# Issue of the three FFN weight loads, split between the constants phase and the ternary quantisation phase

A Trainium2 kernel in raw Bass, reviewed for correctness before it was run.

## The reference

~~~python
import numpy as np
import jax
import jax.numpy as jnp
def _softmax(x, axis=-1):
    return jax.nn.softmax(x, axis=axis)
def _gelu(x):
    return jax.nn.gelu(x, approximate=True)
def _silu(x):
    return jax.nn.silu(x)
def _sigmoid(x):
    return jax.nn.sigmoid(x)
def _layernorm(x, axis=-1, eps=1e-05):
    m = jnp.mean(x, axis=axis, keepdims=True)
    v = jnp.var(x, axis=axis, keepdims=True)
    return (x - m) / jnp.sqrt(v + eps)
def _scatter_add(tgt, idx, src, axis=0):
    return tgt.at[idx].add(src)
def _segment_sum(src, seg, n):
    return jax.ops.segment_sum(src, seg, n)
kernel_name = 'mk_xattn_ffn_d1_seqx_r2_94c7ef'
def setup_inputs(seed: int=0):
    np.random.seed(seed)
    _w = jnp.asarray
    def _rec_inputs():
        import jax
        import jax.numpy as jnp
        _rk = jax.random.key(seed)
        x = -0.0002928 + 1 * jax.random.normal(jax.random.fold_in(_rk, 1), (16, 224, 512), jnp.float32)
        _lenS = 224 - jax.random.randint(jax.random.fold_in(_rk, 7), (16,), 0, max(1, 224 // 4) + 1, jnp.int32)
        _lenS2 = 750 - jax.random.randint(jax.random.fold_in(_rk, 8), (16,), 0, max(1, 750 // 4) + 1, jnp.int32)
        _ctx_1024P = jax.random.normal(jax.random.fold_in(_rk, 11), (16, 16, 512), jnp.float32)
        _ctx_1024c = jax.random.dirichlet(jax.random.fold_in(_rk, 511), 0.3 * jnp.ones((16,), jnp.float32), (16, 750))
        _ctx_1024t = jnp.einsum('bsk,bkd->bsd', _ctx_1024c, _ctx_1024P)
        _ctx_1024t = _ctx_1024t * jax.lax.rsqrt(jnp.mean(jnp.square(_ctx_1024t)) + 1e-12) * 0.953939
        ctx_1024 = 4.13588e-05 + 0.999923 * (_ctx_1024t + 0.3 * jax.random.normal(jax.random.fold_in(_rk, 611), (16, 750, 512), jnp.float32))
        _validS = jnp.arange(224)[None, :] < _lenS[:, None]
        _validS2 = jnp.arange(750)[None, :] < _lenS2[:, None]
        _causal = jnp.tril(jnp.ones((224, 224), dtype=bool))
        mask_BxS2_ik0 = jnp.where(jnp.broadcast_to(_validS2[:, :], (16, 750)), 0, 1).astype(jnp.int32)
        return (x, ctx_1024, mask_BxS2_ik0)
    x, ctx_1024, mask_BxS2_ik0 = _rec_inputs()
    def _L0_xattn_setup():
        import jax, jax.numpy as jnp
        import numpy as np
        H = 512
        NH = 16
        HD = H // NH
        key = jax.random.key(seed)
        ks = jax.random.split(key, 12)
        inp = {'query': jax.random.normal(ks[0], (4, 512, H), dtype=jnp.float32), 'key': jax.random.normal(ks[1], (4, 1024, H), dtype=jnp.float32), 'value': jax.random.normal(ks[2], (4, 1024, H), dtype=jnp.float32), 'key_padding_mask': jax.random.randint(ks[3], (4, 1024), 0, 2, dtype=jnp.int32), 'Wq': jax.random.normal(ks[4], (H, H), dtype=jnp.float32) * (1.0 / np.sqrt(H)), 'bq': jnp.zeros((H,), dtype=jnp.float32), 'Wk': jax.random.normal(ks[5], (H, H), dtype=jnp.float32) * (1.0 / np.sqrt(H)), 'bk': jnp.zeros((H,), dtype=jnp.float32), 'Wv': jax.random.normal(ks[6], (H, H), dtype=jnp.float32) * (1.0 / np.sqrt(H)), 'bv': jnp.zeros((H,), dtype=jnp.float32), 'Wo': jax.random.normal(ks[7], (H, H), dtype=jnp.float32) * (1.0 / np.sqrt(H)), 'bo': jnp.zeros((H,), dtype=jnp.float32)}
        return inp
    _L0_xattn_all = _L0_xattn_setup()
    _L0_xattn_in = {k: v for k, v in _L0_xattn_all.items() if k in ('Wq', 'bq', 'Wk', 'bk', 'Wv', 'bv', 'Wo', 'bo')}
    del _L0_xattn_all
    def _L0_ffn_setup():
        import jax, jax.numpy as jnp
        import numpy as np
        HIDDEN = 512
        INNER = 2048
        def _weight_quant(w):
            scale = 1.0 / jnp.clip(jnp.mean(jnp.abs(w)), 1e-05)
            wq = jnp.clip(jnp.round(w * scale), -1.0, 1.0) / scale
            return w + jax.lax.stop_gradient(wq - w)
        def _act_quant(x):
            scale = 127.0 / jnp.clip(jnp.max(jnp.abs(x), axis=-1, keepdims=True), 1e-05)
            xq = jnp.clip(jnp.round(x * scale), -128.0, 127.0) / scale
            return x + jax.lax.stop_gradient(xq - x)
        def _bitlinear(x, w):
            return jnp.einsum('bsi,oi->bso', _act_quant(x), _weight_quant(w))
        key = jax.random.key(seed)
        k0, k1, k2, k3 = jax.random.split(key, 4)
        x = jax.random.normal(k0, (4, 1024, HIDDEN), dtype=jnp.float32)
        w_gate = jax.random.normal(k1, (INNER, HIDDEN), dtype=jnp.float32) / np.sqrt(HIDDEN)
        w_up = jax.random.normal(k2, (INNER, HIDDEN), dtype=jnp.float32) / np.sqrt(HIDDEN)
        w_down = jax.random.normal(k3, (HIDDEN, INNER), dtype=jnp.float32) / np.sqrt(INNER)
        return {'x': x, 'w_gate': w_gate, 'w_up': w_up, 'w_down': w_down}
    _L0_ffn_all = _L0_ffn_setup()
    _L0_ffn_in = {k: v for k, v in _L0_ffn_all.items() if k in ('w_gate', 'w_up', 'w_down')}
    del _L0_ffn_all
    return {'x': x, 'ctx_1024': ctx_1024, 'mask_BxS2_ik0': mask_BxS2_ik0, 'L0_xattn_Wq': _L0_xattn_in['Wq'], 'L0_xattn_bq': _L0_xattn_in['bq'], 'L0_xattn_Wk': _L0_xattn_in['Wk'], 'L0_xattn_bk': _L0_xattn_in['bk'], 'L0_xattn_Wv': _L0_xattn_in['Wv'], 'L0_xattn_bv': _L0_xattn_in['bv'], 'L0_xattn_Wo': _L0_xattn_in['Wo'], 'L0_xattn_bo': _L0_xattn_in['bo'], 'L0_ffn_w_gate': _L0_ffn_in['w_gate'], 'L0_ffn_w_up': _L0_ffn_in['w_up'], 'L0_ffn_w_down': _L0_ffn_in['w_down']}
def reference(x, ctx_1024, mask_BxS2_ik0, L0_xattn_Wq, L0_xattn_bq, L0_xattn_Wk, L0_xattn_bk, L0_xattn_Wv, L0_xattn_bv, L0_xattn_Wo, L0_xattn_bo, L0_ffn_w_gate, L0_ffn_w_up, L0_ffn_w_down):
    import jax
    import jax.numpy as jnp
    def _L0_xattn_ref(query, key, value, key_padding_mask, Wq, bq, Wk, bk, Wv, bv, Wo, bo):
        import jax, jax.numpy as jnp
        import numpy as np
        H = 512
        NH = 16
        HD = H // NH
        B, Sq, _ = query.shape
        Sk = key.shape[1]
        scaling = HD ** (-0.5)
        q = (query @ Wq + bq).reshape(B, Sq, NH, HD).transpose(0, 2, 1, 3)
        k = (key @ Wk + bk).reshape(B, Sk, NH, HD).transpose(0, 2, 1, 3)
        v = (value @ Wv + bv).reshape(B, Sk, NH, HD).transpose(0, 2, 1, 3)
        scores = jnp.einsum('bhqd,bhkd->bhqk', q, k) * scaling
        scores = jnp.where((key_padding_mask == 0)[:, None, None, :], -jnp.inf, scores)
        attn = jax.nn.softmax(scores, axis=-1)
        out = jnp.einsum('bhqk,bhkd->bhqd', attn, v)
        out = out.transpose(0, 2, 1, 3).reshape(B, Sq, H)
        return out @ Wo + bo
    def _L0_ffn_ref(x, w_gate, w_up, w_down):
        import jax, jax.numpy as jnp
        import numpy as np
        HIDDEN = 512
        INNER = 2048
        def _weight_quant(w):
            scale = 1.0 / jnp.clip(jnp.mean(jnp.abs(w)), 1e-05)
            wq = jnp.clip(jnp.round(w * scale), -1.0, 1.0) / scale
            return w + jax.lax.stop_gradient(wq - w)
        def _act_quant(x):
            scale = 127.0 / jnp.clip(jnp.max(jnp.abs(x), axis=-1, keepdims=True), 1e-05)
            xq = jnp.clip(jnp.round(x * scale), -128.0, 127.0) / scale
            return x + jax.lax.stop_gradient(xq - x)
        def _bitlinear(x, w):
            return jnp.einsum('bsi,oi->bso', _act_quant(x), _weight_quant(w))
        gate = jax.nn.silu(_bitlinear(x, w_gate))
        up = _bitlinear(x, w_up)
        return _bitlinear(gate * up, w_down)
    x = x + _L0_xattn_ref(_layernorm(x, axis=-1), ctx_1024, ctx_1024, mask_BxS2_ik0, L0_xattn_Wq, L0_xattn_bq, L0_xattn_Wk, L0_xattn_bk, L0_xattn_Wv, L0_xattn_bv, L0_xattn_Wo, L0_xattn_bo)
    x = x + _L0_ffn_ref(_layernorm(x, axis=-1), L0_ffn_w_gate, L0_ffn_w_up, L0_ffn_w_down)
    return x
_drawn_inputs = setup_inputs
def setup_inputs(seed=0):
    import zlib
    import numpy as np
    out = dict(_drawn_inputs(seed))
    spreads = {'L0_xattn_bq': (0.0, 0.347),
     'L0_xattn_bk': (0.0, 0.8),
     'L0_xattn_bv': (0.0, 0.1),
     'L0_xattn_bo': (0.0, 0.1)}
    factors = {}
    for name, (base, spread) in spreads.items():
        noise = np.random.default_rng([zlib.crc32(name.encode()), seed]).standard_normal(out[name].shape)
        drawn = base * np.exp(spread * noise) if base else spread * noise
        out[name] = jnp.asarray(drawn.astype(out[name].dtype))
    for name, factor in factors.items():
        out[name] = (out[name] * factor).astype(out[name].dtype)
    return out
~~~

## The kernel before

This version passed the check below.

Parts that the change does not touch are left out, as marked.

~~~python
from contextlib import ExitStack
import concourse.bass as bass
from concourse import mybir
ALU = mybir.AluOpType
ACT = mybir.ActivationFunctionType
AX = mybir.AxisListType
F32 = mybir.dt.float32
F32R = mybir.dt.float32r
BF16 = mybir.dt.bfloat16
FP16 = mybir.dt.float16
I32 = mybir.dt.int32
P = 128
B, SQ, SK, H = 16, 224, 750, 512
NH, HD = 16, 32
INNER = 2048
KC = H // P
TOK = B * SQ
TILES = TOK // P
QT = SQ // 2
WIN = 192
CH = WIN // 2
STARTS = [SK - WIN, SK - 2 * WIN, SK - 3 * WIN, 0]
OVERLAP = 4 * WIN - SK
NWIN = len(STARTS)
UH = NH // 2
UNITS = B * NH // UH
RING = 4
VC = HD + 1
VP = 3 * VC
OP = 3 * HD + 3
ROWS = 3 * HD
AUG = ROWS + 3
FULL = 256
SCALE = HD ** -0.5
MASKED = -(2.0 ** 100)
MAGIC = 12582912.0
EPS = 1e-5
NBLK = INNER // 512
IC = INNER // P
FREE = INNER * H // P
FFN_WEIGHTS = ("gate", "up", "down")
def at_least(eng, sem, value):
    if not isinstance(value, int) or value > 0:
        eng.wait_ge(sem, value)
def consts_phase(nc, c, d, raw, raw_loaded):
    with ExitStack() as ctx:
        sb = lambda n, s, t: ctx.enter_context(nc.sbuf_tensor(n, s, t))
        sem = lambda n: ctx.enter_context(nc.semaphore(n))
        zeros = sb("zeros", [P, P], F32)
        mask_i = sb("mask_i", [B, SK], I32)
        mask_f = sb("mask_f", [B, SK], F32)
        mask_w = sb("mask_w", [B, NWIN, WIN], F32)
        mbias = sb("mbias", [B, NWIN, WIN], F32R)
        bvo_col = sb("bvo_col", [P, KC], F32)
        early = sb("early", [B, 1], F32)
        early1 = sb("early1", [1, 1], F32)
        wo_raw = sb("wo_raw", [P, KC, H], F32)
        bo_row = sb("bo_row", [1, H], F32)
        bvo = sb("bvo", [1, H], F32)
        pm = ctx.enter_context(nc.psum_tensor("pm", [CH, NWIN * 2 * B], F32))
        pe_flag = ctx.enter_context(nc.psum_tensor("pe_flag", [1, B], F32))
        pbo = ctx.enter_context(nc.psum_tensor("pbo", [P, H], F32))
        loaded, zeroed, ident_ready = sem("c_loaded"), sem("c_zeroed"), sem("c_ident")
        chain, turned, row_ready, added = sem("c_chain"), sem("c_turned"), sem("c_row"), sem("c_added")
        spread, stored, finished = sem("c_spread"), sem("c_stored"), sem("c_finished")
        block = ctx.enter_context(nc.Block())
        @block.sync
        def _(sp):
            sp.dma_start(mask_i[:], d["mask"]).then_inc(loaded, 16)
            sp.dma_start(c["bq"][:], d["bq"].rearrange("(c p) -> p c", p=P), allow_slow_non_contiguous=True).then_inc(loaded, 16)
            sp.dma_start(c["bk"][:], d["bk"].rearrange("(c p) -> p c", p=P), allow_slow_non_contiguous=True).then_inc(loaded, 16)
            sp.dma_start(bvo_col[:], d["bv"].rearrange("(c p) -> p c", p=P), allow_slow_non_contiguous=True).then_inc(loaded, 16)
            sp.dma_start(bo_row[:], d["bo"].rearrange("(a n) -> a n", a=1)).then_inc(loaded, 16)
            sp.dma_start(wo_raw[:], d["wo"].rearrange("(c p) n -> p c n", p=P)).then_inc(loaded, 16)
            for m, name in enumerate(FFN_WEIGHTS):
                rows = d[name].shape[0] // P
                sp.dma_start(raw[m][:].rearrange("p (a n) -> p a n", a=rows),
                             d[name].rearrange("(a p) n -> p a n", p=P)).then_inc(raw_loaded[m], 16)
            sp.wait_ge(chain, 4)
            sp.dma_start(d["mbias"], mbias[:].bitcast(F32)).then_inc(stored, 16)
            sp.wait_ge(stored, 16)
        @block.gpsimd
        def _(pool):
            nc.gpsimd.memset(zeros[:], 0.0).then_inc(zeroed, 1)
            pool.wait_ge(zeroed, 1)
            nc.gpsimd.affine_select(out=c["ident"][:], in_=zeros[:], compare_op=ALU.not_equal, fill=1.0,
                                    base=0, pattern=[[-1, P]], channel_multiplier=1).then_inc(ident_ready, 1)
            nc.gpsimd.memset(c["half"][:], -0.5).then_inc(ident_ready, 1)
            nc.gpsimd.memset(c["ones"][:], 1.0).then_inc(ident_ready, 1)
        @block.vector
        def _(dve):
            dve.wait_ge(loaded, 96)
            dve.wait_ge(ident_ready, 3)
            nc.vector.tensor_copy(c["ident_bf"][:], c["ident"][:]).then_inc(finished, 1)
            nc.vector.tensor_scalar(mask_f[:], mask_i[:], 0.0, None, ALU.not_equal).then_inc(chain, 1)
            dve.wait_ge(chain, 1)
            for w, start in enumerate(STARTS):
                ins = nc.vector.tensor_copy(mask_w[:, w, :], mask_f[:, start:start + WIN])
            ins.then_inc(chain, 1)
            dve.wait_ge(chain, 2)
            nc.vector.memset(mask_w[:, NWIN - 1, WIN - OVERLAP:WIN], 0.0).then_inc(chain, 1)
            dve.wait_ge(chain, 3)
            nc.vector.tensor_scalar(mbias[:].rearrange("b w k -> b (w k)"), mask_w[:].rearrange("b w k -> b (w k)"),
                                    -MASKED, MASKED, ALU.mult, ALU.add).then_inc(chain, 1)
            nc.vector.tensor_reduce(early[:], mask_f[:, 0:STARTS[0]], AX.X, ALU.max).then_inc(row_ready, 1)
            dve.wait_ge(turned, 1)
            nc.vector.tensor_copy(c["mask_col"][:].rearrange("k w h b -> k (w h b)"), pm[:]).then_inc(finished, 1)
            nc.vector.tensor_reduce(early1[:], pe_flag[:], AX.X, ALU.max).then_inc(chain, 1)
            dve.wait_ge(chain, 5)
            nc.vector.tensor_copy(c["flag"][:], early1[:]).then_inc(finished, 1)
            nc.vector.tensor_tensor(bvo[:], pbo[0:1, :], bo_row[:], ALU.add).then_inc(added, 1)
            dve.wait_ge(spread, 1)
            nc.vector.tensor_copy(c["bvo"][:], pbo[:]).then_inc(finished, 1)
        @block.tensor
        def _(pe):
            pe.wait_ge(ident_ready, 3)
            pe.wait_ge(chain, 3)
            pe.wait_ge(row_ready, 1)
            for w in range(NWIN):
                for h in range(2):
                    at = (w * 2 + h) * B
                    nc.tensor.transpose(pm[:, at:at + B], mask_w[:, w, h * CH:(h + 1) * CH], c["ident"][0:B, 0:B])
            nc.tensor.transpose(pe_flag[:], early[:], c["ident"][0:B, 0:B])
            pe.wait_ge(loaded, 96)
            for k in range(KC):
                ins = nc.tensor.matmul(pbo[0:1, :], bvo_col[:, k:k + 1], wo_raw[:, k, :], start=(k == 0), stop=(k == KC - 1))
            ins.then_inc(turned, 1)
            pe.wait_ge(added, 1)
            nc.tensor.matmul(pbo[:], c["ones"][0:1, :], bvo[:], start=True, stop=True).then_inc(spread, 1)
def split_weights_phase(nc, c, d, tag, names):
    with ExitStack() as ctx:
        raw = {n: ctx.enter_context(nc.sbuf_tensor(f"{tag}raw_{n}", [P, KC, H], F32)) for n in names}
        loaded = {n: ctx.enter_context(nc.semaphore(f"{tag}raw_loaded_{n}")) for n in names}
        hi_ready = ctx.enter_context(nc.semaphore(tag + "w_hi"))
        lo_ready = ctx.enter_context(nc.semaphore(tag + "w_lo"))
        block = ctx.enter_context(nc.Block())
        @block.sync
        def _(sp):
            for n in names:
                sp.dma_start(raw[n][:], d[n].rearrange("(c p) n -> p c n", p=P)).then_inc(loaded[n], 16)
        @block.scalar
        def _(act):
            for n in names:
                act.wait_ge(loaded[n], 16)
                nc.scalar.activation(c[n][:, 0], raw[n][:], ACT.Copy).then_inc(hi_ready, 1)
        @block.vector
        def _(dve):
            for k, n in enumerate(names):
                dve.wait_ge(hi_ready, k + 1)
                nc.vector.tensor_tensor(c[n][:, 1], raw[n][:], c[n][:, 0].bitcast(F32), ALU.subtract).then_inc(lo_ready, 1)
def ternary_phase(nc, c, d, raw, loaded):
    with ExitStack() as ctx:
        sb = lambda n, s, t: ctx.enter_context(nc.sbuf_tensor(n, s, t))
        sem = lambda n: ctx.enter_context(nc.semaphore(n))
        tern = sb("tern", [P, FREE], BF16)
        junk = sb("junk", [P, FREE], BF16)
        part = sb("part", [P, 3], F32)
        inv = sb("inv", [P, 3], F32)
        tot = ctx.enter_context(nc.psum_tensor("tot", [P, 8], F32))
        pt = [ctx.enter_context(nc.psum_tensor(f"pt{i}", [P, 8, P], BF16)) for i in range(2)]
        summed, totalled, chain = sem("f_summed"), sem("f_totalled"), sem("f_chain")
        scaled, rounded, turned, placed = sem("f_scaled"), sem("f_rounded"), sem("f_turned"), sem("f_placed")
        block = ctx.enter_context(nc.Block())
        GROUPS = 8
        @block.scalar
        def _(act):
            def place(m):
                for g in range(GROUPS):
                    act.wait_ge(turned, m * GROUPS + g + 1)
                    src = pt[g % 2][:]
                    if m < 2:
                        dst = c[FFN_WEIGHTS[m]][:].rearrange("p c (o q) -> p o c q", q=P)[:, 2 * g:2 * g + 2]
                        src = src.rearrange("p (o c) q -> p o c q", o=2)
                    else:
                        a, h = g // 2, g % 2
                        dst = c["down"][:].rearrange("p i (o q) -> p o i q", q=P)[:, a, 8 * h:8 * h + 8]
                    nc.scalar.activation(dst, src, ACT.Copy).then_inc(placed, 1)
            for m in range(3):
                act.wait_ge(loaded[m], 16)
                if m:
                    act.wait_ge(summed, m)
                nc.scalar.activation(junk[:], raw[m][:], ACT.Abs, accum_out=part[:, m:m + 1]).then_inc(summed, 1)
                if m:
                    place(m - 1)
            place(2)
        @block.vector
        def _(dve):
            for m, name in enumerate(FFN_WEIGHTS):
                dve.wait_ge(totalled, m + 1)
                nc.vector.tensor_scalar(c["wmean"][:, m:m + 1], tot[:, m:m + 1], 1.0 / (INNER * H), 1e-5,
                                        ALU.mult, ALU.max).then_inc(chain, 1)
                dve.wait_ge(chain, 2 * m + 1)
                nc.vector.reciprocal(inv[:, m:m + 1], c["wmean"][:, m:m + 1]).then_inc(chain, 1)
                dve.wait_ge(chain, 2 * m + 2)
                r = raw[m]
                nc.vector.tensor_scalar(r[:], r[:], inv[:, m:m + 1], 1.0, ALU.mult, ALU.min).then_inc(scaled, 1)
                dve.wait_ge(scaled, 2 * m + 1)
                nc.vector.tensor_scalar(r[:], r[:], -1.0, MAGIC, ALU.max, ALU.add).then_inc(scaled, 1)
                dve.wait_ge(scaled, 2 * m + 2)
                if m:
                    dve.wait_ge(turned, m * GROUPS)
                nc.vector.tensor_scalar(tern[:], r[:], -MAGIC, None, ALU.add).then_inc(rounded, 1)
        @block.tensor
        def _(pe):
            for m, name in enumerate(FFN_WEIGHTS):
                pe.wait_ge(summed, m + 1)
                nc.tensor.matmul(tot[:, m:m + 1], c["ones"][:], part[:, m:m + 1], start=True, stop=True).then_inc(totalled, 1)
                pe.wait_ge(rounded, m + 1)
                for g in range(GROUPS):
                    n = m * GROUPS + g
                    at_least(pe, placed, n - 1)
                    for k in range(8):
                        at = (g * 8 + k) * P
                        ins = nc.tensor.transpose(pt[g % 2][:, k, :], tern[:, at:at + P], c["ident_bf"][:])
                    ins.then_inc(turned, 1)
def kv_phase(nc, c, d, tag, windows, sems, done=0):
    S4 = 4 * CH
    steps = len(windows) * B // 2
    with ExitStack() as ctx:
        sb = lambda n, s, t: ctx.enter_context(nc.sbuf_tensor(tag + n, s, t))
        ps = lambda n, s, t: ctx.enter_context(nc.psum_tensor(tag + n, s, t))
        def sem(name):
            if name not in sems:
                sems[name] = nc.alloc_semaphore(name="kv_" + name)
            return sems[name]
        x = [sb(f"x{i}", [CH, H], F32) for i in range(4)]
        xT = [sb(f"xT{i}", [P, 2, KC, S4], F32R) for i in range(2)]
        kout = [sb(f"kout{i}", [P, 2, S4], F32R) for i in range(KC)]
        v32 = [sb(f"v32_{i}", [CH, H], F32) for i in range(2)]
        v1f = [sb(f"v1f_{i}", [CH, H], F32) for i in range(2)]
        vout = [sb(f"vout{i}", [CH, NH, 3, VC], BF16) for i in range(4)]
        pT = [ps(f"pT{i}", [P, KC, CH], F32) for i in range(2)]
        pK = [ps(f"pK{i}", [P, S4], F32) for i in range(4)]
        pV = [ps(f"pV{i}", [CH, H], F32) for i in range(2)]
        x_loaded = [sem(f"x_loaded{i}") for i in range(4)]
        turned, hi_ready, lo_ready = sem("turned"), sem("hi_ready"), sem("lo_ready")
        k_ready, k_hi, k_lo = sem("k_ready"), sem("k_hi"), sem("k_lo")
        v_ready, v_taken = sem("v_ready"), sem("v_taken")
        v_high, v_rest, v_mid, v_marked, v_split = sem("v_high"), sem("v_rest"), sem("v_mid"), sem("v_marked"), sem("v_split")
        k_stored = [sem(f"k_stored{i}") for i in range(KC)]
        v_stored = [sem(f"v_stored{i}") for i in range(4)]
        v_zeroed = sem("v_zeroed")
        block = ctx.enter_context(nc.Block())
        def schedule(eng, step):
            per, nw = 2 * len(windows), len(windows)
            turns = steps // per
            def unit(i, k):
                return (per * i + k + done, k % 2, 2 * i + k // nw, windows[k % nw])
            def turn(i, last=False):
                for k in range(per):
                    step(unit(i, k), *(unit(i, k + f) if k + f < per else None if last else unit(i + 1, k + f - per)
                                       for f in (1, 2)))
            step(None, unit(0, 0), unit(0, 1))
            turn(0)
            with eng.Fori(0, turns - 2) as i:
                turn(i + 1)
            turn(turns - 1, last=True)
        @block.sync
        def _(sp):
            def load(n, par, pair, w):
                for j in range(4):
                    at_least(sp, turned, 4 * n + j - 3)
                    k0 = STARTS[w] + (j % 2) * CH
                    sp.dma_start(x[j][:], d["ctx"][bass.ds((2 * pair + j // 2) * SK + k0, CH), :]).then_inc(x_loaded[j], 16)
            def store_keys(n, par, pair, w):
                for m in range(KC):
                    sp.wait_ge(k_lo, KC * n + m + 1)
                    for part in range(2):
                        sp.dma_start(d["kT"][w, part, m * P:(m + 1) * P, bass.ds(2 * WIN * pair, 2 * WIN)],
                                     kout[m][:, part, :].bitcast(F32)).then_inc(k_stored[m], 16)
            def store_values(n, par, pair, w):
                for j in range(4):
                    sp.wait_ge(v_split, 4 * n + j + 1)
                    h = j % 2
                    sp.dma_start(d["v"][w, bass.ds(2 * pair + j // 2, 1), h * CH:(h + 1) * CH, :].rearrange("a k n -> k (a n)"),
                                 vout[j][:].rearrange("k h t d -> k (h t d)")).then_inc(v_stored[j], 16)
            def step(now, ahead, beyond):
                if now:
                    store_keys(*now)
                if beyond:
                    load(*beyond)
                if now:
                    store_values(*now)
            load(done, 0, 0, windows[0])
            schedule(sp, step)
            for m in range(KC):
                sp.wait_ge(k_stored[m], 32 * (done + steps))
            for j in range(4):
                sp.wait_ge(v_stored[j], 16 * (done + steps))
        @block.tensor
        def _(pe):
            def turn_rows(n, par, pair, w, j):
                pe.wait_ge(x_loaded[j], 16 * n + 16)
                at_least(pe, lo_ready, 4 * n + j - 1)
                for k in range(KC):
                    ins = nc.tensor.transpose(pT[j % 2][:, k, :], x[j][:, k * P:(k + 1) * P], c["ident"][0:CH, 0:CH])
                ins.then_inc(turned, 1)
            def keys(n, par, pair, w, m):
                if m == 0:
                    pe.wait_ge(lo_ready, 4 * n + 4)
                at_least(pe, k_lo, KC * n + m - KC + 1)
                for t, (a, b) in enumerate(((0, 0), (0, 1), (1, 0))):
                    for k in range(KC):
                        ins = nc.tensor.matmul(pK[m][:], c["wk"][:, a, k, m * P:(m + 1) * P], xT[par][:, b, k, :],
                                               start=(t == 0 and k == 0), stop=(t == 2 and k == KC - 1))
                ins.then_inc(k_ready, 1)
            def values(n, par, pair, w, j):
                at_least(pe, v_taken, 4 * n + j - 1)
                for t, (a, b) in enumerate(((0, 0), (0, 1), (1, 0))):
                    for k in range(KC):
                        ins = nc.tensor.matmul(pV[j % 2][:], xT[par][:, b, k, j * CH:(j + 1) * CH], c["wv"][:, a, k, :],
                                               start=(t == 0 and k == 0), stop=(t == 2 and k == KC - 1))
                ins.then_inc(v_ready, 1)
            def step(now, ahead, beyond):
                for m in range(KC):
                    if now:
                        keys(*now, m)
                    if ahead:
                        turn_rows(*ahead, m)
                for j in range(4):
                    if now:
                        values(*now, j)
            schedule(pe, step)
        @block.scalar
        def _(act):
            def high_rows(n, par, pair, w, j):
                if j == 0:
                    at_least(act, v_ready, 4 * n - 4)
                act.wait_ge(turned, 4 * n + j + 1)
                nc.scalar.activation(xT[par][:, 0, :, j * CH:(j + 1) * CH], pT[j % 2][:], ACT.Copy).then_inc(hi_ready, 1)
            def high_keys(n, par, pair, w, m):
                act.wait_ge(k_ready, KC * n + m + 1)
                at_least(act, k_stored[m], 32 * n)
                nc.scalar.activation(kout[m][:, 0, :], pK[m][:], ACT.Identity, bias=c["bk"][:, m:m + 1]).then_inc(k_hi, 1)
            def masked_values(n, par, pair, w, j):
                act.wait_ge(v_ready, 4 * n + j + 1)
                at_least(act, v_rest, 4 * n + j - 1)
                nc.scalar.activation(v32[j % 2][:], pV[j % 2][:], ACT.Copy,
                                     scale=c["mask_col"][:, w, j % 2, bass.ds(2 * pair + j // 2, 1)]).then_inc(v_taken, 1)
            def middle_part(n, par, pair, w, j):
                act.wait_ge(v_rest, 4 * n + j + 1)
                nc.scalar.activation(vout[j][:, :, 1, 1:VC], v1f[j % 2][:].rearrange("k (h d) -> k h d", d=HD),
                                     ACT.Copy).then_inc(v_mid, 1)
            def step(now, ahead, beyond):
                for m in range(KC):
                    if now:
                        high_keys(*now, m)
                    if ahead:
                        high_rows(*ahead, m)
                if now:
                    for j in range(4):
                        masked_values(*now, j)
                        if j:
                            middle_part(*now, j - 1)
                    middle_part(*now, 3)
            schedule(act, step)
        @block.vector
        def _(dve):
            def low_rows(n, par, pair, w, j):
                if j == 0:
                    at_least(dve, v_ready, 4 * n - 4)
                dve.wait_ge(hi_ready, 4 * n + j + 1)
                nc.vector.tensor_tensor(xT[par][:, 1, :, j * CH:(j + 1) * CH], pT[j % 2][:],
                                        xT[par][:, 0, :, j * CH:(j + 1) * CH].bitcast(F32), ALU.subtract).then_inc(lo_ready, 1)
            def low_keys(n, par, pair, w, m):
# ... lines 366 to 410 left out
def q_phase(nc, c, d):
    NT = 512
    with ExitStack() as ctx:
        sb = lambda n, s, t: ctx.enter_context(nc.sbuf_tensor("q_" + n, s, t))
        ps = lambda n, s, t: ctx.enter_context(nc.psum_tensor("q_" + n, s, t))
        sem = lambda n: ctx.enter_context(nc.semaphore("q_" + n))
# ... lines 417 to 432 left out
        STEPS = TOK // NT
        def schedule(eng, part):
# ... lines 435 to 441 left out
            part(STEPS - 1, 0, "m")
        @block.sync
        def _(sp):
            def part(n, par, stages):
# ... lines 446 to 517 left out
        def _(pe):
            def part(n, par, stages):
                for m in range(KC):
                    if "m" in stages:
                        if m == 0:
                            pe.wait_ge(lo_ready, 4 * n + 4)
                        at_least(pe, q_lo, KC * n + m - KC + 1)
                        for t, (a, b) in enumerate(((0, 0), (0, 1), (1, 0))):
                            for k in range(KC):
                                ins = nc.tensor.matmul(pQ[m][:], c["wq"][:, a, k, m * P:(m + 1) * P], xT[par][:, b, k, :],
# ... lines 528 to 536 left out
FAST, MAXIMA, WEIGHTS = range(3)
def attention_phase(nc, c, d, tag, mode, sems, acc=None):
    fast, maxima, weights = mode == FAST, mode in (FAST, MAXIMA), mode in (FAST, WEIGHTS)
    ring = RING if fast else 2
    PAIRS = UH // 2
    LOADS = 7
    held = PAIRS if fast else 2
    with ExitStack() as ctx:
        sb = lambda n, s, t: ctx.enter_context(nc.sbuf_tensor(tag + n, s, t))
        ps = lambda n, s, t: ctx.enter_context(nc.psum_tensor(tag + n, s, t))
        def sem(name):
            if maxima and not weights:
                return ctx.enter_context(nc.semaphore(tag + name))
            if name not in sems:
                sems[name] = nc.alloc_semaphore(name="a_" + name)
# ... lines 552 to 570 left out
        ones_ready, s_ready, max_done, chain = sem("ones_ready"), sem("s_ready"), sem("max_done"), sem("chain")
        loaded = [sem(f"loaded{i}") for i in range(ring)]
        if weights:
            rows_turned, row_high, rows_split = sem("rows_turned"), sem("row_high"), sem("rows_split")
# ... lines 575 to 588 left out
        def schedule(eng, step):
# ... lines 590 to 599 left out
            for w in range(NWIN):
# ... lines 601 to 605 left out
                with eng.Fori(1, B) as batch:
                    both(batch)
        @block.sync
        def _(sp):
            def load(turn, s, b, w):
# ... lines 611 to 615 left out
                else:
                    at_least(sp, s_ready, UH * (n - ring + 1))
                rows = slice((s % 2) * UH * HD, (s % 2 + 1) * UH * HD)
                for r, part in enumerate((0, 1, 0)):
                    sp.dma_start(qh[s][r * HD:(r + 1) * HD, :, :].bitcast(F32),
                                 d["qT"][part, rows, bass.ds(b * SQ, SQ)].rearrange("(h d) t -> d h t", d=HD)).then_inc(loaded[s], 16)
                for r, part in enumerate((0, 0, 1)):
                    sp.dma_start(kh[s][r * HD:(r + 1) * HD, :, :].bitcast(F32),
                                 d["kT"][w, part, rows, bass.ds(b * WIN, WIN)].rearrange("(h d) t -> d h t", d=HD)).then_inc(loaded[s], 16)
                sp.dma_start(kh[s][ROWS:ROWS + 1, :, :].bitcast(F32),
                             d["mbias"][bass.ds(b, 1), w:w + 1, :].to_broadcast([1, UH, WIN])).then_inc(loaded[s], 16)
                if weights:
                    at_least(sp, o_ready, PAIRS * (n - ring + 1))
# ... lines 629 to 698 left out
        def _(pe):
            pe.wait_ge(padded, 1)
            def scores(turn, s, b, w, h, last=None):
                n = ring * turn + s
                if h == 0:
                    pe.wait_ge(loaded[s], 16 * LOADS * turn + 16 * LOADS)
                at_least(pe, max_done, UH * n + h - 1)
                if fast and h in (4, 5):
# ... lines 707 to 711 left out
                if last:
                    ins = rows(*last, h % 2)
                ins.then_inc(s_ready, 1)
            def turned_scores(turn, s, b, w, p):
                n = ring * turn + s
                if p == 0:
                    pe.wait_ge(loaded[s], 16 * LOADS * turn + 16 * LOADS)
                    pe.wait_ge(rows_loaded[s], 32 * turn + 32)
                at_least(pe, p_ready, PAIRS * n + p - 1)
# ... lines 721 to 727 left out
            def values(turn, s, b, w, p):
# ... lines 729 to 743 left out
                ins.then_inc(o_ready, 1)
            def rows(turn, s, b, w, q):
                n = ring * turn + s
                pe.wait_ge(max_done, UH * n + UH)
                at_least(pe, rows_split, 2 * (n - 1) + q + 1)
                return nc.tensor.transpose(pS[q][0:UH, 2 * WIN:2 * WIN + QT], mx[s][:, q, :], c["ident"][0:QT, 0:QT])
            def step(now, last, before, old):
                if not fast and weights:
                    rows(*before, 0).then_inc(rows_turned, 1)
                    rows(*before, 1).then_inc(rows_turned, 1)
                for p in range(PAIRS):
                    if before:
                        turned_scores(*before, p)
                    for q in range(2):
                        if now:
                            scores(*now, 2 * p + q, last if p == 1 else None)
                        elif last and p == 1:
                            rows(*last, q).then_inc(s_ready, 1)
                    if old and p < 2:
                        values(*old, p + 2)
# ... lines 764 to 871 left out
def ffn_phase(nc, c, d):
    with ExitStack() as ctx:
        sb = lambda n, s, t: ctx.enter_context(nc.sbuf_tensor("m_" + n, s, t))
        ps = lambda n, s, t: ctx.enter_context(nc.psum_tensor("m_" + n, s, t))
        sem = lambda n: ctx.enter_context(nc.semaphore("m_" + n))
# ... lines 877 to 912 left out
        CA, CB = 7, 8
        def arrived(tile, par):
            return 8 * (tile - par) + 16
        def schedule(eng, step):
# ... lines 917 to 925 left out
            step(TILES, TILES % 4, "c")
        @block.sync
        def _(sp):
            def load(tile, par):
# ... lines 930 to 957 left out
        def _(pe):
# ... lines 959 to 978 left out
            def step(t, slot, stages):
                a, par, nxt = t + 1, slot % 2, 1 - slot % 2
                if "a" in stages:
                    pe.wait_ge(o_lo, a + 1)
                    at_least(pe, x1_ready, a)
                    for i, (u, v) in enumerate(((0, 0), (0, 1), (1, 0))):
                        for k in range(KC):
                            ins = nc.tensor.matmul(pX[:], oT[:, u, k, :], c["wo"][:, v, k, :],
# ... lines 987 to 1137 left out
def build(nc, d):
    c = {}
    with ExitStack() as ctx:
        def keep(name, shape, dtype):
            c[name] = ctx.enter_context(nc.sbuf_tensor(name + "_kept", shape, dtype))
# ... lines 1143 to 1156 left out
        with ExitStack() as early:
            raw = [early.enter_context(nc.sbuf_tensor(f"ffn_raw{i}", [P, FREE], F32)) for i in range(3)]
            raw_loaded = [early.enter_context(nc.semaphore(f"f_loaded{i}")) for i in range(3)]
            consts_phase(nc, c, d, raw, raw_loaded)
            ternary_phase(nc, c, d, raw, raw_loaded)
        all_windows = nc.values_load(c["flag"][0:1, 0:1], min_val=0, max_val=1)
        with ExitStack() as inner:
            for n in ("wq", "wk", "wv"):
                c[n] = inner.enter_context(nc.sbuf_tensor(n + "_kept", [P, 2, KC, H], F32R))
# ... lines 1166 to 1170 left out
        with nc.If(all_windows > 0):
            with ExitStack() as inner:
                for n in ("wk", "wv"):
                    c[n] = inner.enter_context(nc.sbuf_tensor(n + "_again", [P, 2, KC, H], F32R))
# ... lines 1175 to 1180 left out
def general_attention(nc, c, d, sems):
    with ExitStack() as ctx:
        acc = {"mx": ctx.enter_context(nc.sbuf_tensor("acc_mx", [QT, UNITS, 2 * UH], F32)),
               "o": ctx.enter_context(nc.sbuf_tensor("acc_o", [QT, UNITS, 2 * UH * VC], F32))}
        attention_phase(nc, c, d, "gm_", MAXIMA, sems, acc)
        attention_phase(nc, c, d, "gw_", WEIGHTS, sems, acc)
_INS = ['x', 'ctx_1024', 'mask_BxS2_ik0', 'L0_xattn_Wq', 'L0_xattn_bq', 'L0_xattn_Wk', 'L0_xattn_bk', 'L0_xattn_Wv',
        'L0_xattn_bv', 'L0_xattn_Wo', 'L0_xattn_bo', 'L0_ffn_w_gate', 'L0_ffn_w_up', 'L0_ffn_w_down']
_NAMES = ['x', 'ctx', 'mask', 'wq', 'bq', 'wk', 'bk', 'wv', 'bv', 'wo', 'bo', 'gate', 'up', 'down']
def kernel(**inputs):
# ... lines 1191 to 1195 left out
    for name, short in zip(_INS, _NAMES):
        a = _np.ascontiguousarray(inputs[name])
        arrays[f"in_{short}"] = a
        ap = nc.dram_tensor(f"in_{short}", a.shape, mybir.dt.from_np(a.dtype), kind="ExternalInput").ap()
        d[short] = ap.rearrange("b s n -> (b s) n") if short in ("x", "ctx") else ap
    out = nc.dram_tensor("out_0", (B, SQ, H), F32, kind="ExternalOutput").ap()
# ... lines 1202 to 1204 left out
    for name, (shape, dtype) in scratch.items():
        d[name] = nc.dram_tensor(f"scratch_{name}", shape, dtype, kind="Internal").ap()
# ... lines 1207 to 1210 left out
~~~

## The change

The three FFN weight matrices are large, and all of them used to be queued in the constants phase ahead of the store of the mask bias. The change puts the load in a helper, `load_ffn_weight`, and issues only `gate` in the constants phase. `up` and `down` are issued from a new sync block in the ternary phase, each once the previous matrix has landed. The matrices should then arrive in the order in which they are consumed, and the constants phase should no longer share the DMA engines with all 12 MiB of weights.

~~~diff
--- before.py
+++ after.py
@@ -41,8 +41,12 @@
 FFN_WEIGHTS = ("gate", "up", "down")
 def at_least(eng, sem, value):
     if not isinstance(value, int) or value > 0:
         eng.wait_ge(sem, value)
+def load_ffn_weight(sp, d, raw, loaded, m):
+    name = FFN_WEIGHTS[m]
+    sp.dma_start(raw[m][:].rearrange("p (a n) -> p a n", a=d[name].shape[0] // P),
+                 d[name].rearrange("(a p) n -> p a n", p=P)).then_inc(loaded[m], 16)
 def consts_phase(nc, c, d, raw, raw_loaded):
     with ExitStack() as ctx:
         sb = lambda n, s, t: ctx.enter_context(nc.sbuf_tensor(n, s, t))
         sem = lambda n: ctx.enter_context(nc.semaphore(n))
@@ -71,12 +75,9 @@
             sp.dma_start(c["bk"][:], d["bk"].rearrange("(c p) -> p c", p=P), allow_slow_non_contiguous=True).then_inc(loaded, 16)
             sp.dma_start(bvo_col[:], d["bv"].rearrange("(c p) -> p c", p=P), allow_slow_non_contiguous=True).then_inc(loaded, 16)
             sp.dma_start(bo_row[:], d["bo"].rearrange("(a n) -> a n", a=1)).then_inc(loaded, 16)
             sp.dma_start(wo_raw[:], d["wo"].rearrange("(c p) n -> p c n", p=P)).then_inc(loaded, 16)
-            for m, name in enumerate(FFN_WEIGHTS):
-                rows = d[name].shape[0] // P
-                sp.dma_start(raw[m][:].rearrange("p (a n) -> p a n", a=rows),
-                             d[name].rearrange("(a p) n -> p a n", p=P)).then_inc(raw_loaded[m], 16)
+            load_ffn_weight(sp, d, raw, raw_loaded, 0)
             sp.wait_ge(chain, 4)
             sp.dma_start(d["mbias"], mbias[:].bitcast(F32)).then_inc(stored, 16)
             sp.wait_ge(stored, 16)
         @block.gpsimd
@@ -161,8 +162,13 @@
         summed, totalled, chain = sem("f_summed"), sem("f_totalled"), sem("f_chain")
         scaled, rounded, turned, placed = sem("f_scaled"), sem("f_rounded"), sem("f_turned"), sem("f_placed")
         block = ctx.enter_context(nc.Block())
         GROUPS = 8
+        @block.sync
+        def _(sp):
+            for m in (1, 2):
+                sp.wait_ge(loaded[m - 1], 16)
+                load_ffn_weight(sp, d, raw, loaded, m)
         @block.scalar
         def _(act):
             def place(m):
                 for g in range(GROUPS):
~~~

## The check

The check is the build for the chip, then a run in the instruction-level simulator with its race detector on. The run must end, and the outputs must be finite and agree with the reference within bounds. The ways it can end:

A. it passes
B. a data race: two accesses to the same memory (SBUF, PSUM or DRAM) that nothing orders, a PSUM bank conflict among them
C. a semaphore race: a wait that different increments can meet, or an increment or clear that is not ordered with a wait and can change what the wait sees
D. deadlock or hang: instructions wait on each other for ever, whether the build finds the cycle, the simulator stops, or the run times out
E. NaN or inf turns up in an output or on the way
F. wrong values: finite, but they differ from the reference by more than the check allows
G. a read of memory that was never written or still holds another tile's data, or an access out of bounds
H. the build refuses the kernel: no space, an operand or instruction that the hardware rules do not allow, or a check of the builder such as low-precision accumulation
I. the chip stops the program with an error

## The review, before the run

**Landing of raw[m] against its readers.** This is where a moved load would first go wrong.
- The writers of `raw[m]` are one DMA and, later, the in-place `nc.vector.tensor_scalar(r[:], r[:], ...)`.
- The first reader is the `ACT.Abs` activation, guarded by `act.wait_ge(loaded[m], 16)`. That wait was already in the ternary phase, so no reader relied on the loads being issued earlier.
- DVE reaches `raw[m]` only through a chain: `loaded[m]`, Abs, `summed`, the PE matmul, `totalled`, then `dve.wait_ge(totalled, m + 1)`. The DMA write is therefore ordered before the in-place writes.
- The Abs read is ordered before those writes by the same chain.

**Semaphore counts.**
- Each `loaded[m]` gets exactly one DMA of +16: m=0 in the constants phase, m=1 and m=2 in the new sync block.
- The waits on it are at 16. ACT waits on all three, and SP waits on `loaded[0]` and `loaded[1]`. Two engines may wait on one semaphore when neither clears it.
- No second DMA in flight shares a semaphore, so partial counts cannot satisfy a wait.
- In the constants phase the separate `loaded` still counts six loads, 6 × 16 = 96, and `dve.wait_ge(loaded, 96)` is unchanged. The helper receives `raw_loaded` there, so the two are not confused. In `ternary_phase`, `loaded` is the list parameter and is not shadowed.

**Deadlock.**
- SP in the ternary phase waits only on DMA completions: load 0, issued earlier on its own queue, then load 1, which it has just issued.
- ACT waits on `loaded[m]` before `place(m - 1)`, and PE waits on `placed` from group 2 of the first matrix onward. PE can therefore stall until the next matrix lands.
- SP waits on nothing from ACT, PE or DVE, so no cycle closes.

**Lifetime across phases.**
- `raw` and its semaphores belong to the `early` stack, which encloses both phases, so `tern`, `junk` and the other ternary tensors cannot overlay them.
- Load 0 has no wait of its own before the end of the constants block, as all three loads had none before.
- Load 2 may still be in flight when SP finishes its body. ACT waits for it before its last Abs, so it has landed before the block ends and `raw` is freed.

**Later arrival exposing an older race.** PSUM and `tern` hold under any timing:
- `tot` column m+1 is written by PE after `pe.wait_ge(rounded, m + 1)` for the previous m. That follows DVE's read of column m, so the shared bank does not collide.
- Group n writes `pt[n % 2]` after `placed` ≥ n−1, which covers the drain of group n−2.
- `tern` is rewritten after `turned` ≥ 8m, when the eight groups of each earlier matrix have been transposed.
- `junk` is written only by ACT, which waits on `summed` between writes.

**Shapes and layout.**
- The helper takes `a = d[name].shape[0] // P`: 16 for `gate` and `up` (2048 × 512), 4 for `down` (512 × 2048). Both give `FREE` = 8192 columns, and the access patterns match the old ones.
- `for m in (1, 2)` with `FFN_WEIGHTS[m]` loads `up` and `down` into `raw[1]` and `raw[2]`, which are the indices ACT and DVE use.
- The slowest dimension is 128 partitions. Descriptor counts are far below the 65,535 limit that the Trainium skill's "DMA: Bandwidth & Descriptors" page gives.

**Constants phase.** The `mbias` store still waits for `chain` ≥ 4, and `stored` ≥ 16 still closes the SP body.

**Numerics.** No arithmetic changes.

**Least trusted place.** The new SP body in a block that had none. It adds SP waits on semaphores owned by `early`, so their release must come after those waits. Both waits precede the block's end, and ACT's wait on `loaded[2]` implies that SP passed both, because load 2 is issued only afterwards.

Chances: A 95%, B 1.5%, C 1.5%, D 0.7%, E 0.2%, F 0.4%, G 0.3%, H 0.3%, I 0.1%.

Forecast: A.

## The result

The version passed the check.

## Which parts matter

Each of these was run through the same check:

- the change without its part at lines 75 to 78 (from `for m, name in enumerate(FFN_WEIGHTS):`) of the kernel before: failed with a data race ("RaceCondition: Single-core race (core 0) / READ(ffn_raw1) without proper synchronization with prior op WRITE(ffn_raw1) that updates f_loaded1 to 32, but this READ only waited on f_loaded1 >= 16. The prior op is SDMA packets on HWDGE queue of SP (qSPDynamicHW) engines 0,1,2,3,4,5,6,7,8,9,10,11,12,13,14,15 (#10 on engine 0). / Prior Instruction I-137 :  SP DMACopy wait:S[f_loaded0]>=16 out=[dt.float32@ffn_raw1_set:[[8192, 128], [512, 16], [1, 512]]] in=[dt.float32@in_up_set:[[512, 128], [65536, 16], [1, 512]]] queue=qSPDynamicHW mode=Copy oob_is_err=True c")
- the change without its part at lines 165 to 165 (from `@block.scalar`) of the kernel before: deadlocked ("DeadlockException: Deadlock detected! / simulate(): machine quiescent with 44 timeline(s) still parked — deadlock: /   core 0 I-137: parked on SemWait { wait: SyncWait { sync_type: semaphore, id: 101, ant_name: Some("f_loaded1"), wait_mode: sem_ge_imm, wait_value: Some(16), wait_reg: None }, receive_overhead_ns: 4 }")

## Why

**One load per semaphore, over both phases.** ACT guards its read of `raw[m]` with `act.wait_ge(loaded[m], 16)`. That wait covers every DMA write to `raw[m]` here because exactly one DMA of +16 goes to `loaded[m]`. The constants phase now issues `load_ffn_weight(sp, d, raw, raw_loaded, 0)`. The ternary phase issues `load_ffn_weight(sp, d, raw, loaded, m)` for m = 1 and 2. The list is the same object under two names, so the totals are 16, 16 and 16.

The two runs with a part left out show that each half of the move needs the other.
- **Old loop kept, new block added.** `up` and `down` are loaded twice. The second load of `up` waits on `f_loaded0` >= 16, which identifies it as the new block's DMA, and it takes `f_loaded1` to 32. The read of `ffn_raw1` waited only for 16, which the first load alone can meet. The check reported a data race. By the code, ACT's Abs is the read that follows such a wait.
- **Old loop shortened, new block absent.** No instruction increments `loaded[1]`. In code order ACT does the Abs of m = 0, then stops at `act.wait_ge(loaded[1], 16)`, ahead of `place(0)`. The run ended in deadlock, parked on `f_loaded1` >= 16. There is no cycle here: the awaited increment does not exist anywhere.

**No cycle from the new SP body.** SP waits on `loaded[m - 1]`. For m = 1 that is the load queued in the constants phase. For m = 2 it is the load SP has just issued. Neither depends on ACT, PE or DVE. PE can be held back: its group 2 needs `placed` >= 1, which comes from `place(0)`, which ACT runs after the Abs of m = 1, which needs load 1. That chain ends at SP, so it is a delay only. Waiting on `loaded[m]` in place of `loaded[m - 1]` would put each load behind its own completion and hang (not run).

**The buffers outlive the move.** `raw` and `raw_loaded` are opened on the `early` stack, before `consts_phase`, and stay open through `ternary_phase`. Neither phase's own tensors can be given those bytes, so a load issued later writes into memory nobody else holds. ACT's wait on `loaded[2]` precedes its last Abs, so the last load has landed before the stack closes.

**The in-place writes stay behind the load.** DVE writes `r[:]` only after `dve.wait_ge(totalled, m + 1)`. That follows PE's matmul, which follows `summed`, which follows the Abs, which follows `loaded[m]`. The chain predates the change and does not depend on when the load was issued.

**Later arrival is harmless to PSUM and `tern`.** `placed` >= n−1 covers the drain of group n−2 from `pt[n % 2]`, and `turned` >= 8m covers the reads of `tern`. Both are counts, independent of timing.

**The SP waits set the pace only.** The three loads have separate destinations and semaphores, and the version before issued them back to back and passed. No run with only these waits removed from the new block is shown.

The evidence does not say whether the kernel became faster, and no timing is printed.

## On a chip

A simulator pass does not show whether the staged loads help on a chip. By the Trainium skill's "DMA: Bandwidth & Descriptors" page, a DMA carries a fixed cost of about 2 µs, mostly completion latency, and a load that waits for its predecessor's semaphore exposes part of that between loads. The same page supports the ordering itself: the full count of 16 means that all the data has landed.

## The review in hindsight

The forecast was right. The deciding step was "Each `loaded[m]` gets exactly one DMA of +16: m=0 in the constants phase, m=1 and m=2 in the new sync block." The two runs with a part left out break exactly that count, one upward to 32 and one down to 0, and they fail with a data race and a deadlock. The step "SP waits on nothing from ACT, PE or DVE, so no cycle closes" settled the other real danger, and the pass agrees with it.

The review placed its least trust in the new SP body and the release of semaphores owned by `early`, and nothing went wrong there. The two runs with a part left out test the agreement between the two phases over who issues which load. The review had checked that agreement but listed it as one count among several.

## What to carry to other kernels

When a DMA is moved from one phase to another, add up its semaphore's increments over all phases and compare the total with every wait. A load left behind in the old place can let the wait pass on the first arrival while a second write is still coming; here the check reported a data race. A load removed without its replacement leaves a wait that nothing can meet. Check as well that the destination and the semaphore are held open across both phases, that any earlier reader or writer of the destination is ordered before the load at its new place, and that each wait of the issuer can be met without the load it is about to issue.
